# A change to a kernel

A Trainium2 kernel in raw Bass. Each change is traced through the code before it is run; then its result is given, and at the end why.

## The inputs

From the reference program:

~~~python
kernel_name = 'mk_cond_resid_d2_seqx_r4_0dcb30'
~~~

The reference program's inputs, by name, type and shape:

~~~text
x: float32 [2, 1024, 256]
cond_1024: float32 [2, 256]
L0_cond_Wx: float32 [256, 1024]
L0_cond_Wh: float32 [256, 1024]
L0_cond_b: float32 [1024]
L1_cond_weight: float32 [256, 256]
~~~

## The kernel

This version passes the check below.

~~~python
import concourse.bass as bass
from concourse import mybir
from contextlib import ExitStack
P = 128
EPS = 1e-8
F32 = mybir.dt.float32
ACT = mybir.ActivationFunctionType
ALU = mybir.AluOpType
def build(nc, x, cond, Wx, Wh, b, w, out):
    B, SEQ, D = x.shape
    K = D // P
    G = 4
    Q = P // G
    T = 8
    ROWS = T * B
    SETS = 2
    NB = 8
    BODY = NB * T
    R = BODY
    NBODY = SEQ // BODY
    I_, F_, O_, G_ = range(G)
    NU, NF = 3 * B, 2 * B
    NT = NU + NF + B
    SEL = ([(3 * bb + 1, G_, bb) for bb in range(B)] + [(3 * bb + 2, I_, bb) for bb in range(B)]
           + [(NU + 2 * bb + 1, F_, bb) for bb in range(B)] + [(NU + NF + bb, O_, bb) for bb in range(B)])
    C0 = 3
    CELL_COLS = 16
    SCAN1_OUT = slice(C0, C0 + 2 * NU - 1, 2)
    SCAN2_IN = slice(C0 + 1, C0 + 1 + 3 * NF - 2, 3)
    CELL_IN = slice(C0 + 1, C0 + 1 + 6 * B - 5, 6)
    XSTEP = 1
    YSTEPS = list(range(2, 8))
    YDONE = YSTEPS[-1] + 1
    PRODUCTS = 2
    HEAD = 64
    PIECE = 64
    PIECES = P // PIECE
    HC = 2 * K
    ctx = ExitStack()
    with ctx:
        def sb(name, shape):
            return ctx.enter_context(nc.sbuf_tensor(name, shape, F32))
        def sem(name):
            return ctx.enter_context(nc.semaphore(name))
        wx_sb = sb("wx_sb", [P, K, G * D])
        wh_sb = sb("wh_sb", [P, K, G * D])
        bias_sb = sb("bias_sb", [P, G * D])
        ones = sb("ones", [P, Q])
        ident = sb("ident", [P, P])
        sel = sb("sel", [P, T, NT])
        xin = sb("xin", [P, D])
        xT = sb("xT", [P, K, SEQ + R, B])
        xblk = sb("xblk", [P, SETS, K, T, B])
        hst = sb("hst", [P, SETS, K, T * (Q + B)])
        xh = sb("xh", [P, K, B, R])
        gates = sb("gates", [P, K, P])
        scan1_add = sb("scan1_add", [P, NU])
        cell = sb("cell", [P, K, CELL_COLS])
        warmed = sb("warmed", [P, 1])
        tanhc = sb("tanhc", [P, K, B])
        condT = sb("condT", [P, K, B])
        ysq = sb("ysq", [P, K, B])
        yscale = sb("yscale", [P, K, B])
        w_sb = sb("w_sb", [P, K, D])
        wsq = sb("wsq", [P, K, D])
        demod = sb("demod", [P, B, D])
        wmod = sb("wmod", [P, B, K, D])
        ores = sb("ores", [P, NBODY + 1, D])
        pA = [[ctx.enter_context(nc.psum_tensor(f"pA{s}{j}", [P, 512], F32)) for j in range(K)] for s in range(SETS)]
        pT = [ctx.enter_context(nc.psum_tensor(f"pT{j}", [P, 512], F32)) for j in range(K)]
        pX = [ctx.enter_context(nc.psum_tensor(f"pX{s}", [P, 512], F32)) for s in range(2)]
        x_loaded, cond_loaded, w_loaded, wx_loaded, wh_loaded, bias_loaded, out_written = (sem(n) for n in (
            "x_loaded", "cond_loaded", "w_loaded", "wx_loaded", "wh_loaded", "bias_loaded", "out_written"))
        buffers_zeroed, ident_zeroed, ident_ready, operands_ready = (sem(n) for n in (
            "buffers_zeroed", "ident_zeroed", "ident_ready", "operands_ready"))
        ys_ready, squares_ready, demod_summed, demod_added, demod_rooted, demod_ready, wmod_ready = (sem(n) for n in (
            "ys_ready", "squares_ready", "demod_summed", "demod_added", "demod_rooted", "demod_ready", "wmod_ready"))
        x_transposed, xT_ready, xblk_ready, block_filled = (sem(n) for n in (
            "x_transposed", "xT_ready", "xblk_ready", "block_filled"))
        xh_ready, result_summed, result_ready = (sem(n) for n in ("xh_ready", "result_summed", "result_ready"))
        sums_ready = [sem(f"sums_ready{j}") for j in range(K)]
        sigmoids_ready = [sem(f"sigmoids_ready{j}") for j in range(K)]
        gates_transposed = [sem(f"gates_transposed{j}") for j in range(K)]
        u_ready = [sem(f"u_ready{j}") for j in range(K)]
        cell_ready = [sem(f"cell_ready{j}") for j in range(K)]
        cells_kept = sem("cells_kept")
        tanh_ready = [sem(f"tanh_ready{j}") for j in range(K)]
        h_ready = [sem(f"h_ready{j}") for j in range(K)]
        block = ctx.enter_context(nc.Block())
        def chunk(q, j):
            return slice(q * D + j * P, q * D + (j + 1) * P)
        def hcols(ls, j):
            blk, t = divmod(ls, T)
            return hst[:, blk % SETS, j, (Q + B) * t:(Q + B) * t + B]
        @block.sync
        def _(sp):
            def load(body):
                for bb in range(B):
                    sp.dma_start(xin[bb * R:(bb + 1) * R, :], x[bb, bass.ds(body * R, R), :]).then_inc(x_loaded, 16)
            def store(body):
                for bb in range(B):
                    sp.dma_start(out[bb, bass.ds(body * R, R), :],
                                 ores[bb * R:(bb + 1) * R, bass.ds(body + 1, 1), :].rearrange("p o d -> p (o d)")
                                 ).then_inc(out_written, 16)
            load(0)
            sp.dma_start(w_sb[:, :, :], w.rearrange("(k p) o -> p k o", p=P)).then_inc(w_loaded, 16)
            sp.dma_start(wx_sb[:, :, :], Wx.rearrange("(k p) g -> p k g", p=P)).then_inc(wx_loaded, 16)
            for body in (1, 2):
                sp.wait_ge(x_transposed, K * body)
                load(body)
            with sp.Fori(1, NBODY - 2) as it:
                sp.wait_ge(x_transposed, it * K + 2 * K)
                load(it + 2)
                sp.wait_ge(result_ready, it + 1)
                store(it - 1)
            sp.wait_ge(x_transposed, NBODY * K)
            load(NBODY - 1)
            for body in range(NBODY - 3, NBODY):
                sp.wait_ge(result_ready, body + 2)
                store(body)
            sp.wait_ge(out_written, 16 * B * NBODY)
        @block.gpsimd
        def _(pool):
            pool.memset(ident[:, :], 0.0).then_inc(ident_zeroed, 1)
            pool.wait_ge(ident_zeroed, 1)
            pool.affine_select(out=ident[:, :], in_=ident[:, :], compare_op=ALU.not_equal, fill=1.0,
                               base=0, pattern=[[-1, P]], channel_multiplier=1).then_inc(ident_ready, 1)
            for n in range(HC):
                pool.memset(xh[:, n // 2, :, n % 2 * (R // 2):(n % 2 + 1) * (R // 2)], 0.0).then_inc(xh_ready, 1)
            pool.wait_ge(xT_ready, K)
            pool.tensor_copy(xblk[:, 0, :, :, :], xT[:, :, 0:T, :]).then_inc(xblk_ready, 1)
            with pool.Fori(0, NBODY) as it:
                for n in range(NB):
                    st = n % SETS
                    blk = it * NB + n
                    pool.wait_ge(block_filled, blk + 1)
                    pool.wait_ge(xh_ready, blk * HC + HC)
                    if n == NB - 1:
                        pool.wait_ge(xT_ready, it * K + 2 * K)
                    pool.tensor_copy(xblk[:, 1 - st, :, :, :],
                                     xT[:, :, bass.ds((it * NB + (n + 1)) * T, T), :]).then_inc(xblk_ready, 1)
                    for j in range(K):
                        pool.wait_ge(h_ready[j], (it * NB + (n + 1)) * T + 1)
                    if n == 0:
                        pool.wait_ge(result_summed, it + 1)
                    for j in range(K):
                        diag = [hst[:, m, j, :].rearrange("p (t c) -> p t c", c=Q + B)[:, :, 0:B] for m in range(SETS)]
                        xhj = xh[:, j, :, n * T:(n + 1) * T].rearrange("p b t -> p t b")
                        pool.tensor_tensor(xhj[:, 0:T - 1, :], xblk[:, st, j, 0:T - 1, :],
                                           diag[st][:, 1:T, :], ALU.add).then_inc(xh_ready, 1)
                        pool.tensor_tensor(xhj[:, T - 1:T, :], xblk[:, st, j, T - 1:T, :],
                                           diag[1 - st][:, 0:1, :], ALU.add).then_inc(xh_ready, 1)
        @block.scalar
        def _(act):
            for bb in range(B):
                act.dma_start(condT[:, :, bb], cond[bb, :].rearrange("(k p) -> p k", p=P),
                              allow_slow_non_contiguous=True).then_inc(cond_loaded, 16)
            act.wait_ge(buffers_zeroed, 1)
            act.dma_start(bias_sb[0:1, :], b.rearrange("(a n) -> a n", a=1)).then_inc(bias_loaded, 16)
            act.dma_start(wh_sb[:, :, :], Wh.rearrange("(k p) g -> p k g", p=P)).then_inc(wh_loaded, 16)
            act.wait_ge(demod_added, 1)
            act.activation(demod[:, :, :], demod[:, :, :], ACT.Sqrt).then_inc(demod_rooted, 1)
            act.activation(warmed[:, :], ones[:, 0:1], ACT.Sigmoid)
            def result(slot):
                act.wait_ge(result_summed, slot + 1)
                act.activation(ores[:, bass.ds(slot, 1), :].rearrange("p o d -> p (o d)"), pX[0][:, 0:D],
                               ACT.Copy).then_inc(result_ready, 1)
            with act.Fori(0, NBODY) as it:
                i = it * BODY
                for ls in range(BODY):
                    st, t = divmod(ls, T)
                    st %= SETS
                    for j in range(K):
                        act.wait_ge(sums_ready[j], i + (ls + 1))
                        for lo in range(0, P, PIECE):
                            act.activation(gates[:, j, lo:lo + PIECE], pA[st][j][:, lo:lo + PIECE],
                                           ACT.Sigmoid).then_inc(sigmoids_ready[j], 1)
                    for j in range(K):
                        act.wait_ge(cell_ready[j], i + (ls + 1))
                        act.activation(tanhc[:, j, :], pT[j][:, NT + 1:NT + NF:2], ACT.Tanh,
                                       scale=2.0).then_inc(tanh_ready[j], 1)
                    if ls == YDONE:
                        result(it)
            result(NBODY)
        @block.tensor
        def _(pe):
            def transposes(k):
                pe.transpose(pX[1][:, k * P:(k + 1) * P], xin[:, k * P:(k + 1) * P], ident[:, :]).then_inc(x_transposed, 1)
            pe.wait_ge(ident_ready, 1)
            pe.wait_ge(x_loaded, 16 * B)
            for k in range(K):
                transposes(k)
            pe.wait_ge(squares_ready, 1)
            for bb in range(B):
                for k in range(K):
                    last = pe.matmul(pX[0][:, bb * D:(bb + 1) * D], ysq[:, k, bb:bb + 1].broadcast_to([P, P]), wsq[:, k, :],
                                     start=(k == 0), stop=(k == K - 1))
            last.then_inc(demod_summed, 1)
            def filler(bank):
                pe.matmul(pX[bank][0:Q, 3 * P:4 * P], ones[:, :], wh_sb[:, 0, 0:P], start=True, stop=True)
            def fill(st, j, part):
                for q in range(G):
                    if part == 0:
                        last = pe.matmul(pA[st][j][q * Q:(q + 1) * Q, 0:P], ones[:, :], bias_sb[:, chunk(q, j)],
                                         start=True, stop=False, skip_group_check=True)
                    else:
                        last = pe.matmul(pA[st][j][q * Q:q * Q + ROWS, 0:P], xblk[:, st, part - 1, :, :],
                                         wx_sb[:, part - 1, chunk(q, j)], start=False, stop=False, skip_group_check=True)
                return last
            FILLS = [(j, part) for j in range(K) for part in range(1 + K)]
            def rec(st, t, j, k, lo=0, hi=P):
                M = B * (t + 1)
                for q in range(G):
                    last = pe.matmul(pA[st][j][q * Q:q * Q + M, lo:hi], hst[:, st, k, Q * t:Q * t + M],
                                     wh_sb[:, k, q * D + j * P + lo:q * D + j * P + hi],
                                     start=False, stop=True, skip_group_check=True)
                return last
            pe.wait_ge(operands_ready, 4)
            pe.wait_ge(xblk_ready, 1)
            for j, part in FILLS:
                last = fill(0, j, part)
            last.then_inc(block_filled, 1)
            for _ in range(24):
                filler(1)
            LAYER = ([(k, wmod, lo) for k in range(K) for lo in range(0, D, P)] + [(k, ident, k * P) for k in range(K)])
            def layer(n):
                k, what, lo = LAYER[n]
                for bb in range(B):
                    rhs = ident[:, :] if what is ident else wmod[:, bb, k, lo:lo + P]
                    last = pe.matmul(pX[0][bb * R:(bb + 1) * R, lo:lo + P], xh[:, k, bb, :], rhs, start=(n == 0),
                                     stop=(n == len(LAYER) - 1), skip_group_check=True)
                if n == len(LAYER) - 1:
                    last.then_inc(result_summed, 1)
            with pe.Fori(0, NBODY) as it:
                i = it * BODY
                for ls in range(BODY):
                    blk, t = divmod(ls, T)
                    st = blk % SETS
                    pe.wait_ge(h_ready[0], i + (ls + 1))
                    rec(st, t, 0, 0)
                    rec(st, t, 1, 0, 0, HEAD)
                    pe.wait_ge(h_ready[1], i + (ls + 1))
                    rec(st, t, 0, 1).then_inc(sums_ready[0], 1)
                    rec(st, t, 1, 0, HEAD, P)
                    pe.wait_ge(cells_kept, i + (ls + 1))
                    rec(st, t, 1, 1).then_inc(sums_ready[1], 1)
                    for j in range(K):
                        for n in range(PIECES):
                            lo = n * PIECE
                            pe.wait_ge(sigmoids_ready[j], (i + ls) * PIECES + (n + 1))
                            last = pe.matmul(pT[j][lo:lo + PIECE, 0:NT], gates[:, j, lo:lo + PIECE], sel[:, t, :],
                                             start=True, stop=True)
                        last.then_inc(gates_transposed[j], 1)
                    work = 0
                    n = t - (T - len(FILLS))
                    if n >= 0:
                        work = 1
                        if n == 0:
                            pe.wait_ge(xblk_ready, it * NB + (blk + 2))
                        last = fill(1 - st, *FILLS[n])
                        if n == len(FILLS) - 1:
                            last.then_inc(block_filled, 1)
                    if ls == XSTEP:
                        pe.wait_ge(x_loaded, it * (16 * B) + 2 * 16 * B)
                        for k in range(K):
                            transposes(k)
                    if ls in YSTEPS:
                        work += 1
                        if ls == YSTEPS[0]:
                            pe.wait_ge(xh_ready, it * (NB * HC) + HC)
                        layer(YSTEPS.index(ls))
                    for _ in range(PRODUCTS - work):
                        filler(0 if ls < YSTEPS[0] else 1)
            pe.wait_ge(xh_ready, (NBODY * NB + 1) * HC)
            for n in range(len(LAYER)):
                layer(n)
        @block.vector
        def _(dve):
            dve.memset(bias_sb[:, :], 0.0).then_inc(buffers_zeroed, 1)
            dve.memset(ones[:, :], 1.0).then_inc(operands_ready, 1)
            dve.memset(hst[:, :, :, :], 0.0).then_inc(buffers_zeroed, 1)
            dve.memset(sel[:, :, :], 0.0).then_inc(buffers_zeroed, 1)
            dve.memset(cell[:, :, :], 0.0).then_inc(buffers_zeroed, 1)
            dve.memset(scan1_add[:, :], 0.0).then_inc(buffers_zeroed, 1)
            dve.wait_ge(buffers_zeroed, 5)
            dve.memset(scan1_add[:, 0:NU:3], 1.0)
            dve.memset(scan1_add[:, 1:NU:3], -0.5)
            dve.wait_ge(ident_ready, 1)
            for n, q, bb in SEL:
                dve.tensor_copy(sel[:, :, n], ident[:, q * Q + bb:q * Q + ROWS:B])
            def untangle(k, row):
                dve.wait_ge(x_transposed, row // R * K + K)
                dve.tensor_copy(xT[:, k, bass.ds(row, R), :].rearrange("p t b -> p b t"),
                                pX[1][:, k * P:(k + 1) * P].rearrange("p (b t) -> p b t", b=B)).then_inc(xT_ready, 1)
            for k in range(K):
                untangle(k, 0)
            dve.wait_ge(cond_loaded, 16 * B)
            dve.tensor_scalar(yscale[:, :, :], condT[:, :, :], 1.0 / D ** 0.5, None, ALU.mult).then_inc(ys_ready, 1)
            dve.wait_ge(ys_ready, 1)
            dve.tensor_tensor(ysq[:, :, :], yscale[:, :, :], yscale[:, :, :], ALU.mult)
            dve.wait_ge(w_loaded, 16)
            dve.tensor_tensor(wsq[:, :, :], w_sb[:, :, :], w_sb[:, :, :], ALU.mult).then_inc(squares_ready, 1)
            g_cols = slice(G_ * D, (G_ + 1) * D)
            dve.wait_ge(bias_loaded, 16)
            dve.tensor_scalar(bias_sb[:, g_cols], bias_sb[:, g_cols], 2.0, None, ALU.mult).then_inc(operands_ready, 1)
            dve.wait_ge(wx_loaded, 16)
            dve.tensor_scalar(wx_sb[:, :, g_cols], wx_sb[:, :, g_cols], 2.0, None, ALU.mult).then_inc(operands_ready, 1)
            dve.wait_ge(wh_loaded, 16)
            dve.tensor_scalar(wh_sb[:, :, g_cols], wh_sb[:, :, g_cols], 2.0, None, ALU.mult).then_inc(operands_ready, 1)
            dve.wait_ge(demod_summed, 1)
            dve.tensor_scalar(demod[:, :, :], pX[0][:, :].rearrange("p (b d) -> p b d", b=B), EPS, None,
                              ALU.add).then_inc(demod_added, 1)
            dve.wait_ge(demod_rooted, 1)
            dve.reciprocal(demod[:, :, :], demod[:, :, :]).then_inc(demod_ready, 1)
            dve.wait_ge(demod_ready, 1)
            for bb in range(B):
                for k in range(K):
                    dve.scalar_tensor_tensor(out=wmod[:, bb, k, :], in0=w_sb[:, k, :], scalar=yscale[:, k, bb:bb + 1],
                                             in1=demod[:, bb, :], op0=ALU.mult, op1=ALU.mult).then_inc(wmod_ready, 1)
            dve.wait_ge(wmod_ready, B * K)
            dve.memset(tanhc[:, :, :], 0.0).then_inc(cells_kept, 1)
            for j in range(K):
                dve.tensor_copy(hcols(0, j), condT[:, j, :]).then_inc(h_ready[j], 1)
            with dve.Fori(0, NBODY) as it:
                i = it * BODY
                for ls in range(BODY):
                    blk, t = divmod(ls, T)
                    if t == T - 1:
                        dve.wait_ge(xh_ready, it * (NB * HC) + (blk + 1) * HC)
                    for step, j in (("u", 0), ("cell", 0), ("u", 1), ("h", 0), ("cell", 1), ("keep", 0), ("h", 1),
                                    ("keep", 1)):
                        if step == "u":
                            dve.wait_ge(gates_transposed[j], i + (ls + 1))
                            dve.tensor_tensor_scan(cell[:, j, SCAN1_OUT], pT[j][:, 0:NU], scan1_add[:, :], 0.0,
                                                   ALU.mult, ALU.add).then_inc(u_ready[j], 1)
                        elif step == "cell":
                            dve.wait_ge(u_ready[j], i + (ls + 1))
                            dve.tensor_tensor_scan(pT[j][:, NT:NT + NF], pT[j][:, NU:NU + NF],
                                                   cell[:, j, SCAN2_IN], 0.0, ALU.mult, ALU.add).then_inc(cell_ready[j], 1)
                        elif step == "keep":
                            dve.wait_ge(cell_ready[j], i + (ls + 1))
                            keep = dve.tensor_copy(cell[:, j, CELL_IN], pT[j][:, NT + 1:NT + NF:2])
                            if j == K - 1:
                                keep.then_inc(cells_kept, 1)
                        else:
                            dve.wait_ge(tanh_ready[j], i + (ls + 1))
                            dve.tensor_tensor(hcols(ls + 1, j), tanhc[:, j, :], pT[j][:, NU + NF:NT],
                                              ALU.mult).then_inc(h_ready[j], 1)
                    if ls == XSTEP + 1:
                        for k in range(K):
                            untangle(k, (it + 1) * R)
_INS = ['x', 'cond_1024', 'L0_cond_Wx', 'L0_cond_Wh', 'L0_cond_b', 'L1_cond_weight']
_OUTS = [((2, 1024, 256), 'float32')]
def kernel(**inputs):
    import numpy as _np
    import concourse.bacc as _bacc
    from concourse import mybir as _mybir
    from concourse.bass_utils import run_bass_kernel_spmd as _run
    nc = _bacc.Bacc("TRN2", target_bir_lowering=False, num_devices=1)
    arrays, args = {}, []
    for name in _INS:
        a = _np.ascontiguousarray(inputs[name])
        arrays[f"in_{name}_dram"] = a
        args.append(nc.dram_tensor(f"in_{name}_dram", a.shape, _mybir.dt.from_np(a.dtype), kind="ExternalInput").ap())
    for i, (shape, dtype) in enumerate(_OUTS):
        dt = _mybir.dt.from_np(_np.dtype(dtype))
        args.append(nc.dram_tensor(f"out_{i}_dram", shape, dt, kind="ExternalOutput").ap())
    build(nc, *args)
    r = _run(nc, [arrays], core_ids=[0])
    got = tuple(r.results[0][f"out_{i}_dram"] for i in range(len(_OUTS)))
    return got[0]
~~~

## The check

Each version is built for the chip and then run in the instruction-level simulator with its race detector on. The run must end, and the outputs must be finite and agree with the reference within bounds. A version can fail by a data race, a semaphore race, a deadlock, NaN or inf, wrong values, a read of memory that it has not written, or a refusal by the build. The simulator fills memory that was never written with NaN and refuses most reads of bytes that still belong to an earlier tile. The race detector takes semaphore waits and drains, with what follows from them, as order. Queue order serves between TensorE's matmuls and transposes, except in the row-tile case below; on another engine it does not order a compute instruction's write after an earlier compute instruction's read, whatever the distance. It also counts as data races, when nothing orders them, two engines on one PSUM bank and 32-partition quadrant, reads included; two matmuls from different row tiles of one tiling mode into one bank and quadrant; and two Pool instructions in which different Q7 cores both read or both write the same 16 partitions, the cores being counted from each operand's start partition. A wait on an engine's compute instruction covers its earlier compute instructions. Most reads of SBUF or PSUM bytes last written under another tensor's name are refused, padding included.

## Change 1, to the kernel above

~~~diff
--- before.py
+++ after.py
@@ -19,15 +19,17 @@
     R = BODY
     NBODY = SEQ // BODY
     I_, F_, O_, G_ = range(G)
-    NU, NF = 3 * B, 2 * B
-    NT = NU + NF + B
-    SEL = ([(3 * bb + 1, G_, bb) for bb in range(B)] + [(3 * bb + 2, I_, bb) for bb in range(B)]
-           + [(NU + 2 * bb + 1, F_, bb) for bb in range(B)] + [(NU + NF + bb, O_, bb) for bb in range(B)])
-    C0 = 3
-    CELL_COLS = 16
-    SCAN1_OUT = slice(C0, C0 + 2 * NU - 1, 2)
-    SCAN2_IN = slice(C0 + 1, C0 + 1 + 3 * NF - 2, 3)
-    CELL_IN = slice(C0 + 1, C0 + 1 + 6 * B - 5, 6)
+    SCAN1_ADD = (2.0, -1.0, 0.0, 1.0, 0.0, 1.0, 0.0)
+    N1 = len(SCAN1_ADD)
+    NT = B * N1
+    SEL = [(N1 * bb + n, q, bb) for bb in range(B) for n, q in ((1, G_), (2, I_), (4, F_), (6, O_))]
+    CSTEP = N1
+    C0 = CSTEP + 3
+    U, F, O = C0 + 2 * 2, C0 + 2 * 4, C0 + 2 * 6
+    C, ZERO = U - CSTEP, F - CSTEP
+    CELL_COLS = C0 + 2 * NT
+    def apart(first, step, n):
+        return slice(first, first + step * (n - 1) + 1, step)
     XSTEP = 1
     YSTEPS = list(range(2, 8))
     YDONE = YSTEPS[-1] + 1
@@ -54,8 +56,8 @@
         hst = sb("hst", [P, SETS, K, T * (Q + B)])
         xh = sb("xh", [P, K, B, R])
         gates = sb("gates", [P, K, P])
-        scan1_add = sb("scan1_add", [P, NU])
-        cell = sb("cell", [P, K, CELL_COLS])
+        scan1_add = sb("scan1_add", [P, NT])
+        cell = sb("cell", [P, 2, K, CELL_COLS])
         warmed = sb("warmed", [P, 1])
         tanhc = sb("tanhc", [P, K, B])
         condT = sb("condT", [P, K, B])
@@ -82,8 +84,6 @@
         sigmoids_ready = [sem(f"sigmoids_ready{j}") for j in range(K)]
         gates_transposed = [sem(f"gates_transposed{j}") for j in range(K)]
         u_ready = [sem(f"u_ready{j}") for j in range(K)]
-        cell_ready = [sem(f"cell_ready{j}") for j in range(K)]
-        cells_kept = sem("cells_kept")
         tanh_ready = [sem(f"tanh_ready{j}") for j in range(K)]
         h_ready = [sem(f"h_ready{j}") for j in range(K)]
         block = ctx.enter_context(nc.Block())
@@ -176,9 +176,12 @@
                             act.activation(gates[:, j, lo:lo + PIECE], pA[st][j][:, lo:lo + PIECE],
                                            ACT.Sigmoid).then_inc(sigmoids_ready[j], 1)
                     for j in range(K):
-                        act.wait_ge(cell_ready[j], i + (ls + 1))
-                        act.activation(tanhc[:, j, :], pT[j][:, NT + 1:NT + NF:2], ACT.Tanh,
-                                       scale=2.0).then_inc(tanh_ready[j], 1)
+                        act.wait_ge(u_ready[j], i + (ls + 1))
+                        for bb in range(B):
+                            c, f, u = (n + 2 * N1 * bb for n in (C, F, U))
+                            last = act.activation(tanhc[:, j, bb:bb + 1], cell[:, ls % 2, j, f:f + 1], ACT.Tanh,
+                                                  scale=cell[:, ls % 2, j, c:c + 1], bias=cell[:, ls % 2, j, u:u + 1])
+                        last.then_inc(tanh_ready[j], 1)
                     if ls == YDONE:
                         result(it)
             result(NBODY)
@@ -242,7 +245,6 @@
                     pe.wait_ge(h_ready[1], i + (ls + 1))
                     rec(st, t, 0, 1).then_inc(sums_ready[0], 1)
                     rec(st, t, 1, 0, HEAD, P)
-                    pe.wait_ge(cells_kept, i + (ls + 1))
                     rec(st, t, 1, 1).then_inc(sums_ready[1], 1)
                     for j in range(K):
                         for n in range(PIECES):
@@ -280,11 +282,12 @@
             dve.memset(ones[:, :], 1.0).then_inc(operands_ready, 1)
             dve.memset(hst[:, :, :, :], 0.0).then_inc(buffers_zeroed, 1)
             dve.memset(sel[:, :, :], 0.0).then_inc(buffers_zeroed, 1)
-            dve.memset(cell[:, :, :], 0.0).then_inc(buffers_zeroed, 1)
+            dve.memset(cell[:, :, :, :], 0.0).then_inc(buffers_zeroed, 1)
             dve.memset(scan1_add[:, :], 0.0).then_inc(buffers_zeroed, 1)
             dve.wait_ge(buffers_zeroed, 5)
-            dve.memset(scan1_add[:, 0:NU:3], 1.0)
-            dve.memset(scan1_add[:, 1:NU:3], -0.5)
+            for n, value in enumerate(SCAN1_ADD):
+                if value != 0.0:
+                    dve.memset(scan1_add[:, n:NT:N1], value)
             dve.wait_ge(ident_ready, 1)
             for n, q, bb in SEL:
                 dve.tensor_copy(sel[:, :, n], ident[:, q * Q + bb:q * Q + ROWS:B])
@@ -318,7 +321,6 @@
                     dve.scalar_tensor_tensor(out=wmod[:, bb, k, :], in0=w_sb[:, k, :], scalar=yscale[:, k, bb:bb + 1],
                                              in1=demod[:, bb, :], op0=ALU.mult, op1=ALU.mult).then_inc(wmod_ready, 1)
             dve.wait_ge(wmod_ready, B * K)
-            dve.memset(tanhc[:, :, :], 0.0).then_inc(cells_kept, 1)
             for j in range(K):
                 dve.tensor_copy(hcols(0, j), condT[:, j, :]).then_inc(h_ready[j], 1)
             with dve.Fori(0, NBODY) as it:
@@ -327,24 +329,19 @@
                     blk, t = divmod(ls, T)
                     if t == T - 1:
                         dve.wait_ge(xh_ready, it * (NB * HC) + (blk + 1) * HC)
-                    for step, j in (("u", 0), ("cell", 0), ("u", 1), ("h", 0), ("cell", 1), ("keep", 0), ("h", 1),
-                                    ("keep", 1)):
+                    for step, j in (("u", 0), ("cell", 0), ("u", 1), ("h", 0), ("cell", 1), ("h", 1)):
                         if step == "u":
                             dve.wait_ge(gates_transposed[j], i + (ls + 1))
-                            dve.tensor_tensor_scan(cell[:, j, SCAN1_OUT], pT[j][:, 0:NU], scan1_add[:, :], 0.0,
+                            dve.tensor_tensor_scan(cell[:, ls % 2, j, apart(C0, 2, NT)], pT[j][:, 0:NT], scan1_add[:, :], 0.0,
                                                    ALU.mult, ALU.add).then_inc(u_ready[j], 1)
                         elif step == "cell":
                             dve.wait_ge(u_ready[j], i + (ls + 1))
-                            dve.tensor_tensor_scan(pT[j][:, NT:NT + NF], pT[j][:, NU:NU + NF],
-                                                   cell[:, j, SCAN2_IN], 0.0, ALU.mult, ALU.add).then_inc(cell_ready[j], 1)
-                        elif step == "keep":
-                            dve.wait_ge(cell_ready[j], i + (ls + 1))
-                            keep = dve.tensor_copy(cell[:, j, CELL_IN], pT[j][:, NT + 1:NT + NF:2])
-                            if j == K - 1:
-                                keep.then_inc(cells_kept, 1)
+                            dve.tensor_tensor_scan(cell[:, (ls + 1) % 2, j, apart(C - CSTEP, CSTEP, 2 * B)],
+                                                   cell[:, ls % 2, j, apart(ZERO, CSTEP, 2 * B)],
+                                                   cell[:, ls % 2, j, apart(C, CSTEP, 2 * B)], 0.0, ALU.mult, ALU.add)
                         else:
                             dve.wait_ge(tanh_ready[j], i + (ls + 1))
-                            dve.tensor_tensor(hcols(ls + 1, j), tanhc[:, j, :], pT[j][:, NU + NF:NT],
+                            dve.tensor_tensor(hcols(ls + 1, j), tanhc[:, j, :], cell[:, ls % 2, j, apart(O, 2 * N1, B)],
                                               ALU.mult).then_inc(h_ready[j], 1)
                     if ls == XSTEP + 1:
                         for k in range(K):
~~~

### Trace

1. Hunks in order, with B = 2, D = 256, K = 2, T = 8, BODY = 64, NBODY = 16.
- Constants: N1 = 7, NT = 14 (was 12), C0 = 10, U = 14, F = 18, O = 22, C = 7, ZERO = 11, CELL_COLS = 38; `SEL` is renumbered and `apart` is new.
- Tensors: `scan1_add` becomes [128, 14]; `cell` becomes [128, 2, 2, 38].
- Semaphores `cell_ready` and `cells_kept` go.
- ScalarE: tanh becomes two [128, 1] activations per j, read from `cell`, awaiting `u_ready`.
- TensorE: the wait on `cells_kept` goes.
- VectorE set-up: the memset of `cell` is wider, the `scan1_add` memsets change, the memset of `tanhc` goes.
- VectorE loop: scan 1 covers 14 columns, scan 2 goes SBUF to SBUF into the other half of `cell`, "keep" goes, and h reads o from `cell`.

2. Selection. `SEL` gives columns 1, 2, 4, 6 and 8, 9, 11, 13 the gates G, I, F, O. Each source, `ident[:, q * Q + bb:q * Q + ROWS:B]`, has 8 elements, matching T. Columns 0, 3, 5, 7, 10, 12 keep the memset's zero. The product into `pT[j][lo:lo + PIECE, 0:NT]` is 14 columns of a 512-column bank. Zero columns times finite sigmoids give zero in pT; all 32 rows of every gate group were filled by the bias product.

3. Scan 1, state = pT * state + add, with add (2, -1, 0, 1, 0, 1, 0). Column 0 gives 2. Column 1 gives 2*sigmoid(2g) - 1, which is tanh(g), since g's weights were doubled. Column 2 gives i*tanh(g) = u. Column 3 gives 1 and column 4 gives f. Column 5 gives 1 and column 6 gives o. Column 7 restarts with 2 for the second batch row. Outputs go to cell columns 10, 12, ..., 36, so u, f, o are at 14, 18, 22 and 28, 32, 36. These match U, F, O and those plus 14. The slice ends at 37, below 38.

4. Scan 2. in0 is at 11, 18, 25, 32; in1 at 7, 14, 21, 28; out at 0, 7, 14, 21 of the other half. Are 11 and 25 really zero? Scan 1 writes only even columns and scan 2 writes 0, 7, 14, 21, so both keep the memset's zero. State 0 is 0 + c0. State 1 is f0*c0 + u0, stored at 7, which is C. State 2 is 0*state + c1, with c1 at 21. State 3 is f1*c1 + u1, stored at 21, which is C + 14. The stray old c1 lands at column 14, U of the other half. Does anything read it as u? Scan 1 of the next step overwrites 14, and both readers of U await that step's `u_ready`. It closes there.

5. Tanh: input f, `scale` c, `bias` u, hence tanh(f*c + u), the new cell unhalved. The old factor `scale=2.0` belonged to halved cells, which -0.5 had produced; both are gone. The Trainium skill says ACTIVATE computes func(scale * in + bias), with scale and bias as immediates or per-partition pointers, so two [128, 1] fp32 SBUF operands are legal. For bb = 1 the offset is `2 * N1 * bb` = 14, giving 21, 32, 28. Correct.

6. Parity over trips. At ls = 0 `cell[0]` has c = 0 from the memset, and scan 2 writes c into `cell[1]`. At ls = 1 that half is read and `cell[0]` is written. At ls = 63 (parity 1) `cell[0]` is written, and the next body starts with parity 0. BODY is even, so the alternation survives the loop edge.

7. First reads. `buffers_zeroed` still has five increments (bias, hst, sel, cell, scan1_add), and `dve.wait_ge(buffers_zeroed, 5)` comes before the column memsets. Those touch disjoint columns. Their first reader, scan 1, comes after VectorE has awaited its own later `wmod_ready`, so they are complete. Without its memset, `tanhc[:, j, :]` has both columns written by ScalarE before h, which awaits `tanh_ready[j]`. That increment rides the second activation, and a wait on it covers the first. One increment per step matches i + ls + 1.

8. Scan 2 increments nothing. Who orders its write before the next step's reads and before scan 1's overwrite of column 14? VectorE issues u0, cell0, u1, h0, cell1, h1. A wait on h1's `h_ready[1]` covers cell0 and cell1. TensorE awaits `h_ready[1]` at i + ls + 1 before incrementing `sums_ready[0]`; ScalarE awaits that and increments `sigmoids_ready[0]`; TensorE awaits that and increments `gates_transposed[0]`; VectorE awaits that before the next u0. Thus the entire previous step is complete before the next scan 1, and ScalarE's read of c, after `u_ready`, inherits the order. DRAIN is not relied on.

9. Writes after reads in `cell`. Scan 2 of step ls writes the half used at ls - 1. ScalarE's readers there were awaited through `tanh_ready[j]` by h at ls - 1. VectorE's own readers, scan 2 and h of ls - 1, are covered by the chain of step 8. Scan 1 of ls writes that step's half, whose last readers were at ls - 2. Within one step, scan 2 and tanh only read `cell[ls % 2]`, and h reads o there after the `u_ready[j]` wait in "cell". Ordered throughout.

10. Removing `cells_kept`: did it protect pT? Formerly keep and h read pT late. Now only scan 1 reads pT[j], and ScalarE does not touch it. The next product into pT[j] follows the `h_ready[1]` wait, which covers u0 and u1 of the step before. So no bank of pT is shared in time.

11. Other users of the removed wait. `rec(st, t, 1, 0, 0, HEAD)` writes pA[st][1] after only `h_ready[0]`; ScalarE's sigmoids of j = 1 precede tanh 0, which h0 awaited, so they are covered. For pX[1], the untangle at ls = 2 reads all partitions. Does a filler overlap it? At ls = 2 to 7 a fill and a layer product make work 2, so there are none. At ls = 8 two fillers go to pX[1], after an `h_ready` wait that covers the untangle. Transposes of the next body are later still. `tanhc` at ls + 1 is rewritten after `u_ready`, after h of ls.

12. Waits and deadlock. ScalarE issues both j's sigmoids, then awaits `u_ready[0]`, then `u_ready[1]`. VectorE's h0 needs tanh 0 only, and u1 before it needs `gates_transposed[1]`, which depends on sigmoids already issued. No cycle. `u_ready` now has two waiters, both with >= on increments of one instruction and no clear. No remaining line names `cell_ready`, `cells_kept` or `NU`.

13. Legality. Scan 1 has one PSUM input and one SBUF input. Scan 2's inputs and output start at partition 0 in SBUF, so no quadrant mismatch arises, and its output is in a different half from its inputs. The multiplying h operand is a two-element stride-14 slice ending at 37. SBUF grows by about half a KiB per partition, which is small.

14. Weighing: no fault stands. The riskiest new access is scan 2's unsignalled write of c into the other half, closed by `pe.wait_ge(h_ready[1], i + (ls + 1))` with the `gates_transposed` waits after it. The forecast is a pass.

Verdict before the run: it passes the check (chance of passing: 92 in 100).

### Result

The version passed the check.

## Why change 1 passed

A near version failed with a data race:

~~~text
PsumBankConflict: PSUM bank conflict (core 0): Activation READ(pT0) and the earlier DVE READ(pT0) both use PSUM bank 4, partitions 0-31, and nothing orders them: the earlier instruction is DVE instruction #34 and engine Activation is only synchronized with DVE instructions through #33.
[cut]
~~~

From that version to this one (the hunks that bear on the fault; 2 others are left out):

~~~diff
--- before.py
+++ after.py
@@ -20,13 +20,15 @@
     NBODY = SEQ // BODY
     I_, F_, O_, G_ = range(G)
-    NU, NF = 3 * B, 2 * B
-    NT = NU + NF + B
-    SEL = ([(3 * bb + 1, G_, bb) for bb in range(B)] + [(3 * bb + 2, I_, bb) for bb in range(B)]
-           + [(NU + 2 * bb + 1, F_, bb) for bb in range(B)] + [(NU + NF + bb, O_, bb) for bb in range(B)])
-    C0 = 3
-    CELL_COLS = 16
-    SCAN1_OUT = slice(C0, C0 + 2 * NU - 1, 2)
-    SCAN2_IN = slice(C0 + 1, C0 + 1 + 3 * NF - 2, 3)
-    SCAN2_OUT = slice(C0 - 2, C0 - 2 + 3 * NF - 2, 3)
+    SCAN1_ADD = (2.0, -1.0, 0.0, 1.0, 0.0, 1.0, 0.0)
+    N1 = len(SCAN1_ADD)
+    NT = B * N1
+    SEL = [(N1 * bb + n, q, bb) for bb in range(B) for n, q in ((1, G_), (2, I_), (4, F_), (6, O_))]
+    CSTEP = N1
+    C0 = CSTEP + 3
+    U, F, O = C0 + 2 * 2, C0 + 2 * 4, C0 + 2 * 6
+    C, ZERO = U - CSTEP, F - CSTEP
+    CELL_COLS = C0 + 2 * NT
+    def apart(first, step, n):
+        return slice(first, first + step * (n - 1) + 1, step)
     XSTEP = 1
     YSTEPS = list(range(2, 8))
@@ -177,6 +179,6 @@
                         act.wait_ge(u_ready[j], i + (ls + 1))
                         for bb in range(B):
-                            c, f, u = C0 + 1 + 6 * bb, NU + 2 * bb + 1, C0 + 4 + 6 * bb
-                            last = act.activation(tanhc[:, j, bb:bb + 1], pT[j][:, f:f + 1], ACT.Tanh,
+                            c, f, u = (n + 2 * N1 * bb for n in (C, F, U))
+                            last = act.activation(tanhc[:, j, bb:bb + 1], cell[:, ls % 2, j, f:f + 1], ACT.Tanh,
                                                   scale=cell[:, ls % 2, j, c:c + 1], bias=cell[:, ls % 2, j, u:u + 1])
                         last.then_inc(tanh_ready[j], 1)
@@ -330,13 +333,14 @@
                         if step == "u":
                             dve.wait_ge(gates_transposed[j], i + (ls + 1))
-                            dve.tensor_tensor_scan(cell[:, ls % 2, j, SCAN1_OUT], pT[j][:, 0:NU], scan1_add[:, :], 0.0,
+                            dve.tensor_tensor_scan(cell[:, ls % 2, j, apart(C0, 2, NT)], pT[j][:, 0:NT], scan1_add[:, :], 0.0,
                                                    ALU.mult, ALU.add).then_inc(u_ready[j], 1)
                         elif step == "cell":
                             dve.wait_ge(u_ready[j], i + (ls + 1))
-                            dve.tensor_tensor_scan(cell[:, (ls + 1) % 2, j, SCAN2_OUT], pT[j][:, NU:NU + NF],
-                                                   cell[:, ls % 2, j, SCAN2_IN], 0.0, ALU.mult, ALU.add)
+                            dve.tensor_tensor_scan(cell[:, (ls + 1) % 2, j, apart(C - CSTEP, CSTEP, 2 * B)],
+                                                   cell[:, ls % 2, j, apart(ZERO, CSTEP, 2 * B)],
+                                                   cell[:, ls % 2, j, apart(C, CSTEP, 2 * B)], 0.0, ALU.mult, ALU.add)
                         else:
                             dve.wait_ge(tanh_ready[j], i + (ls + 1))
-                            dve.tensor_tensor(hcols(ls + 1, j), tanhc[:, j, :], pT[j][:, NU + NF:NT],
+                            dve.tensor_tensor(hcols(ls + 1, j), tanhc[:, j, :], cell[:, ls % 2, j, apart(O, 2 * N1, B)],
                                               ALU.mult).then_inc(h_ready[j], 1)
                     if ls == XSTEP + 1:
~~~

The easiest break is on the PSUM bank of `pT[j]`. ScalarE's tanh now awaits only `u_ready[j]`, which the first scan increments, while VectorE goes on to the second scan. In the near version tanh read `pT[j][:, f:f + 1]`, and the second scan read `pT[j][:, NU:NU + NF]` with nothing ordering the two. The message names two reads of pT0 on partitions 0-31, with Activation synchronized with DVE only through #33. Likely #33 is the first scan and #34 the second; the message does not name the lines.

Here the first scan runs over `pT[j][:, 0:NT]` and its add values pass f and o through to `cell`. Tanh, the second scan and h then read `cell` (h also `tanhc`) and no longer `pT[j]`, so the first scan is pT's only reader, and `u_ready[j]` covers it. Two reads of the same SBUF bytes by ScalarE and VectorE are no conflict.

In the kernel before the change, tanh awaited `cell_ready[j]`, and `("keep", 0)` stood after `("h", 0)`, which awaits tanh.

The deciding rule, that two engines on one bank and quadrant collide, reads included, is in the check, the message and the Trainium skill's PSUM page.

On a chip. No chip run of this version is shown, and a pass in the simulator leaves that open.

The trace in hindsight. The forecast was right. Step 10 decided it: "Now only scan 1 reads pT[j], and ScalarE does not touch it." Steps 8 and 9 close the other real risk, the unsignalled second scan, through `h_ready[1]`, `sums_ready[0]`, `sigmoids_ready[0]` and `gates_transposed[0]`. Step 14 ranked that scan riskiest, while the near version failed on the PSUM bank that step 10 had closed. Recounted: scan outputs at 14, 18, 22 and 28, 32, 36; zeros at 11 and 25; SBUF growth 480 for `cell`, 32 for `scan1_add` and 64 for `sel`, whose last dimension `NT` goes from 12 to 14 and which step 1 does not list: 576 bytes, still about half a KiB. The pass settles the doubts on column 14 and the removed `cells_kept` wait for the simulator only.

To carry over. When a wait is moved to an earlier producer, list every engine's remaining reads of that PSUM bank and quadrant, since two reads collide too. Copying the needed values to SBUF in the one instruction that the wait covers removes the overlap.
